# A change to a kernel

A Trainium2 kernel in raw Bass. Each change is traced through the code before it is run; then its result is given, and at the end why.

## The inputs

The reference program's inputs, by name, type and shape:

~~~text
x: float32 [16, 128, 128]
ctx_1024: float32 [16, 128, 128]
L0_xattn_igate_w: float32 [8, 384]
L0_xattn_igate_b: float32 [8]
L0_xattn_fgate_w: float32 [8, 384]
L0_xattn_fgate_b: float32 [8]
L0_xattn_ln_scale: float32 [128]
L0_ffn_k0: bool [256, 512]
L0_ffn_k1: bool [512, 512]
L0_ffn_k2: bool [512, 128]
L0_ffn_s0: float32 []
L0_ffn_s1: float32 []
L0_ffn_s2: float32 []
~~~

## The kernel

This version passes the check below. Parts that the changes do not touch are left out, as marked.

~~~python
from contextlib import ExitStack
import concourse.bass as bass
from concourse import mybir
F32 = mybir.dt.float32
F16 = mybir.dt.float16
BF16 = mybir.dt.bfloat16
U8 = mybir.dt.uint8
ALU = mybir.AluOpType
ACT = mybir.ActivationFunctionType
B, S, D = 16, 128, 128
NH = 8
DH = D // NH
GB = 4
NG = B // GB
FG = 2
NF = B // FG
FFN_LAG = 5
SLOTS = B + FFN_LAG + 2
F = 512
FT = F // 128
FU = 2
ACT_HEADS = 2
FB = 3
LAST = 2 * FT // FU
VW = 32
ONE = DH
TOK = FG * S
XR = 3 * GB
LN_EPS = 1e-5
EPS = 1e-6
LOWEST = -3.0e38
DIRECT = GB
NEVER = 1e30
QK_SCALE = 1.0 / DH ** 0.5
X2_SCALE = 2.0 ** 12
W0_SCALE = 2.0 ** -4
W1_SCALE = 2.0 ** -9
OUT_SCALE = 8.0 / (X2_SCALE * W0_SCALE * W1_SCALE)
def ffn_of_slot(n):
    f, r = divmod(n - FFN_LAG, FG)
    early, late = (([(f - 1, 3)], [(f, 0), (f, 1)]), ([(f - 1, LAST)], [(f, 2)]))[r]
    return tuple([(i, m) for i, m in part if 0 <= i < NF] for part in (early, late))
SUMS = [at for n in range(SLOTS) for part in ffn_of_slot(n) for at in part]
HIDDEN_SUMS = [at for at in SUMS if at[1] < LAST]
def sums_to(f, m):
    return SUMS.index((f, m)) + 1
def hidden_to(f, m):
    return HIDDEN_SUMS.index((f, m)) + 1
def xattn_ffn(nc, x, ctx_in, igate_w, igate_b, fgate_w, fgate_b, ln_scale, k0, k1, k2, s0, s1, s2, running_max, out):
    with ExitStack() as stack:
        def sb(name, shape, dt=F32):
            return stack.enter_context(nc.sbuf_tensor(name, shape, dt))
        def ps(name, shape, dt=F32):
            return stack.enter_context(nc.psum_tensor(name, shape, dt))
        def sem(name):
            return stack.enter_context(nc.semaphore(name))
        ident = sb("ident", [128, 128])
        ident16 = sb("ident16", [128, 128], F16)
# ... lines 59 to 62 left out
        gate_b = sb("gate_b", [128, 3])
        lns = sb("lns", [128, D])
        ident_b = sb("ident_b", [128, 128], BF16)
        above = sb("above", [128, S], BF16)
# ... lines 67 to 80 left out
        mv_q = sb("mv_q", [128, GB, 2])
        ve_q = sb("ve_q", [128, GB])
        rs_q = sb("rs_q", [128, GB])
        qcT = sb("qcT", [128, 2, GB, 2, S])
        q_heads = sb("q_heads", [128, 2, GB, NH // 2, S])
        f_drop = sb("f_drop", [128, S])
        f_abs = sb("f_abs", [128, S])
        f_exp = sb("f_exp", [128, S])
        f_ln = sb("f_ln", [128, S])
        cumf = sb("cumf", [128, S])
        a_row = sb("a_row", [128, S])
        max_row = sb("max_row", [128, 2, S])
# ... lines 93 to 95 left out
        maxb = sb("maxb", [128, 2, GB, NH, S])
        dmat = sb("dmat", [128, 2, NH, S])
        cmat = sb("cmat", [128, 2, NH, S])
# ... lines 99 to 109 left out
        ve_x = sb("ve_x", [128, 2])
        rs_x = sb("rs_x", [128, 2])
        x2 = sb("x2", [128, 2, D])
        x2p = sb("x2p", [128, 2, 2, D], F16)
        x2T = sb("x2T", [128, 2, 2, TOK], F16)
        h1 = sb("h1", [128, FT, 2, TOK], F16)
        h2 = sb("h2", [128, FT, 2, TOK], F16)
        outb = sb("outb", [128, 2, FG, D])
        pG = ps("pG", [128, 4, S])
        pS = ps("pS", [128, NH, S])
        pO = ps("pO", [128, 4, S])
        pX = ps("pX", [128, 2 * TOK], F32)
        pF = [ps(f"pF{i}", [128, 2, TOK], F32) for i in range(FB)]
        ctx_loaded = [sem(f"ctx_loaded{g}") for g in range(NG)]
        x_loaded = [sem(f"x_loaded{g}") for g in range(NG)]
# ... lines 125 to 142 left out
        turned_out = sem("turned_out")
# ... lines 144 to 150 left out
        am_taken = sem("am_taken")
# ... lines 152 to 155 left out
        heads_spread = [sem(f"heads_spread{p}") for p in range(2)]
        scores_ready = sem("scores_ready")
        exp_ready = sem("exp_ready")
        direct_spread = sem("direct_spread")
        c_ready = sem("c_ready")
        pv_ready = sem("pv_ready")
        oT_ready = sem("oT_ready")
        o_turned = sem("o_turned")
# ... lines 164 to 171 left out
        x2_high = sem("x2_high")
        x2_low = sem("x2_low")
        x2_turned = sem("x2_turned")
        x2T_ready = sem("x2T_ready")
        ffn_sums = sem("ffn_sums")
        ffn_high = sem("ffn_high")
        ffn_low = sem("ffn_low")
        out_ready = sem("out_ready")
# ... lines 180 to 183 left out
        def group_rows(dram, g):
            return dram[GB * g:GB * (g + 1)].rearrange("b s d -> s b d")
        def ffn_place(f, m):
            return pF[SUMS.index((f, m)) % FB][:, :]
        def direct_place(n, half):
            bank = 2 * (n % 2) + half
            if bank == FB:
                return pX[:, :].rearrange("p (h s) -> p h s", s=S)
            return pF[bank][:, :].rearrange("p a (h s) -> p (a h) s", s=S)
        def turn_place(g, part):
            if g == 1:
                return pS[:, 0:4] if part == 1 else pS[:, 4:8]
            return pG[:, :]
        def am_place(g):
            return pO[:, 2:4] if g == 0 else pG[:, 2:4]
        x2_turn = pX[:, :].bitcast(F16).rearrange("p (w e t) -> p w e t", w=2, e=2)
        def hidden(f, m, part):
            tile = FU * m % FT
            return (h1 if m < LAST // 2 else h2)[:, tile:tile + FU, part]
        def spread_head(queue, g, h):
            queue.dma_start(q_heads[DH * h:DH * (h + 1), g % 2, :, h % 4],
                            qcT[DH * h:DH * (h + 1), g % 2, :, 0]).then_inc(heads_spread[g % 2], 16)
        def store(sp, f):
            sp.wait_ge(out_ready, f + 1)
            sp.dma_start(out[FG * f:FG * (f + 1)].rearrange("b s d -> s b d"),
                         outb[:, f % 2]).then_inc(out_stored[f % 2], 16)
        block = stack.enter_context(nc.Block())
        @block.sync
        def _(sp):
            def load_x(g):
                sp.dma_start(xs[:, GB * g:GB * (g + 1)], group_rows(x, g)).then_inc(x_loaded[g], 16)
            def load_ctx(g):
                sp.dma_start(cs_in[:, GB * g:GB * (g + 1)], group_rows(ctx_in, g)).then_inc(ctx_loaded[g], 16)
            load_x(0)
            for n, bias in enumerate((igate_b, fgate_b)):
# ... lines 219 to 236 left out
            for g in range(1, NG):
                p = g % 2
                sp.wait_ge(max_ready, g + 1)
                sp.dma_start(running_max[g], max_row[:, p, :]).then_inc(max_stored, 16)
                sp.wait_ge(max_stored, 16 * g)
                if g >= 3:
                    sp.wait_ge(exp_ready, GB * (g - 1))
                for j in range(GB):
                    sp.dma_start(maxb[:, p, j], running_max[g:g + 1, 32 * j:32 * j + NH].broadcast_to(
                        [128, NH, S])).then_inc(max_spread[p][j], 16)
# ... lines 247 to 250 left out
            for p in range(2):
                sp.wait_ge(out_stored[p], 16 * (NF // 2))
        @block.tensor
        def _(pe):
            def turn(g, part):
                if part == 1:
                    pe.wait_ge(ctx_loaded[g], 16)
                    if g >= 2:
                        pe.wait_ge(am_taken, g)
                else:
                    pe.wait_ge(xn_ready, GB * (g + 1))
                    if g != 1:
                        pe.wait_ge(turned_out, 2 * g + 1)
                for n in range(GB * g, GB * (g + 1)):
                    last = pe.transpose(turn_place(g, part)[:, n % GB], cs_in[:, n] if part == 1 else xn[:, n % (2 * GB)], ident[:, :])
                last.then_inc(turned, 1)
            def gates(g):
                if g == 0:
                    pe.wait_ge(gatew_ready, 1)
                pe.wait_ge(turned_out, 2 * (g + 1))
                for n in range(2):
                    for part, w in enumerate((wq, wkv)):
                        for j in range(GB):
                            last = pe.matmul(pG[32 * j:32 * j + VW, n], w[:, n, :], qcT[:, g % 2, j, part],
                                             start=(part == 0), stop=(part == 1))
                last.then_inc(gates_ready, 1)
            def turn_a(g):
                pe.wait_ge(a_ready, g + 1)
                if g >= 1:
                    pe.wait_ge(am_taken, g)
                pe.transpose(am_place(g)[:, 0], a_row[:, :], ident[:, :]).then_inc(am_turned, 1)
            def turn_m(g):
                pe.wait_ge(m_ready, g + 1)
                if g == 0:
                    pe.wait_ge(aT_ready, 1)
                pe.transpose(am_place(g)[:, 1], m_row[:, :], ident[:, :]).then_inc(am_turned, 1)
            def bar(n):
                if n >= 2:
                    pe.wait_ge(exp_ready, n - 1)
                for half in range(2):
                    pe.matmul(direct_place(n, half), ident_b[:, :], above[:, :].unsqueeze(1).broadcast_to([128, 4, S]),
                              start=True, stop=False)
            def spread_max(batches, half):
                pe.wait_ge(max_ready, 1)
                for i in range(4):
                    h = 4 * half + i
                    for n in batches:
                        rows = slice(32 * n, 32 * (n + 1))
                        last = pe.matmul(direct_place(n, half)[:, i],
                                         ident[rows, 32 * n + h:32 * n + h + 1].broadcast_to([32, 128]),
                                         max_row[rows, 0], start=False, stop=(i == 3))
                last.then_inc(direct_spread, 1)
            def bar_and_spread(n):
                bar(n)
                for half in range(2):
                    spread_max((n,), half)
            def scores(n):
                g, j = divmod(n, GB)
                if n == 0:
                    pe.wait_ge(turned_out, 4)
                if j == 0:
                    pe.wait_ge(heads_spread[g % 2], 16 * NH * (g // 2 + 1))
                for half in range(2):
                    if n >= 1:
                        pe.wait_ge(c_ready, 2 * (n - 1) + half + 1)
                    rows = slice(64 * half, 64 * (half + 1))
                    pe.matmul(pS[:, 4 * half:4 * half + 4].rearrange("p h s -> p (h s)"), qcT[rows, g % 2, j, 1],
                              q_heads[rows, g % 2, j].rearrange("p h s -> p (h s)"),
                              start=True, stop=True).then_inc(scores_ready, 1)
            def weigh(n):
                pe.wait_ge(vals_ready, n + 1)
                if n == 0:
                    pe.wait_ge(am_taken, 1)
                else:
                    pe.wait_ge(o_read, n)
                for half in range(2):
                    pe.wait_ge(c_ready, 2 * n + half + 1)
                    for i in range(4):
                        h = 4 * half + i
                        last = pe.matmul(pO[32 * i:32 * i + VW, half], vals[:, n // GB % 2, n % GB, h],
                                         cmat[:, n % 2, h], start=True, stop=True)
                last.then_inc(pv_ready, 1)
            def turn_o(n):
                pe.wait_ge(oT_ready, n + 1)
                for half in range(2):
                    last = pe.transpose(pO[:, 2 + half], oT[:, n % 2, half], ident[:, :])
                last.then_inc(o_turned, 1)
            def turn_x2(n):
                f, j = divmod(n, FG)
                if j == 0 and f >= 2:
                    pe.wait_ge(x2T_ready, f - 1)
                pe.wait_ge(x2_high, n + 1)
                pe.wait_ge(x2_low, n + 1)
                for part in range(2):
                    last = pe.transpose(x2_turn[:, f % 2, part, S * j:S * (j + 1)], x2p[:, n % 2, part], ident16[:, :])
                last.then_inc(x2_turned, 1)
            def ffn(f, m):
                at = SUMS.index((f, m))
                if at >= FB:
                    f_before, m_before = SUMS[at - FB]
                    if m_before == LAST:
                        pe.wait_ge(out_ready, f_before + 1)
                    else:
                        pe.wait_ge(ffn_low, hidden_to(f_before, m_before))
                bank = ffn_place(f, m)
                if m == LAST:
                    for j in range(FG):
                        for k in range(FT):
                            if j == 0 and k % FU == 0:
                                pe.wait_ge(ffn_low, hidden_to(f, LAST // 2 + k // FU))
                            for part in range(2):
                                last = pe.matmul(bank[:, 0, D * j:D * (j + 1)], h2[:, k, part, S * j:S * (j + 1)],
                                                 w2[:, k], start=(k == 0 and part == 0),
                                                 stop=(k == FT - 1 and part == 1))
                    last.then_inc(ffn_sums, 1)
                    return
                for u in range(FU):
                    tile = (FU * m + u) % FT
                    columns = slice(128 * tile, 128 * (tile + 1))
                    if m < LAST // 2:
                        if m == 0:
                            pe.wait_ge(w02_ready, 2)
                            pe.wait_ge(x2T_ready, f + 1)
                        for part in range(2):
                            last = pe.matmul(bank[:, u], w0[:, columns], x2T[:, f % 2, part],
                                             start=(part == 0), stop=(part == 1))
                    else:
                        pe.wait_ge(w1_ready, 2)
                        for k in range(FT):
                            if u == 0 and k % FU == 0:
                                pe.wait_ge(ffn_low, hidden_to(f, k // FU))
                            for part in range(2):
                                last = pe.matmul(bank[:, u], w1[:, k, columns], h1[:, k, part],
                                                 start=(k == 0 and part == 0), stop=(k == FT - 1 and part == 1))
                last.then_inc(ffn_sums, 1)
            def keep_busy(products):
                for _ in range(products):
                    pe.matmul(pF[FB - 1][:, 0, 0:128], ident[:, :], ident[:, :], start=True, stop=True)
            pe.wait_ge(ident_ready, 1)
            keep_busy(8)
            pe.wait_ge(consts_ready, 1)
# ... lines 392 to 395 left out
            for j in range(GB):
                last = pe.matmul(pF[0][32 * j:32 * j + VW, 0, 6 * NH:6 * NH + 2], ident[0:NH, 0:VW], bias_in[:, :], start=True, stop=True)
            last.then_inc(gatew_turned, 1)
            turn(0, 1)
            keep_busy(8)
            turn(0, 0)
            keep_busy(2)
            gates(0)
            turn(1, 1)
            keep_busy(4)
            bar(0)
            bar(1)
            turn(1, 0)
            turn_a(0)
            spread_max((0, 1), 0)
            spread_max((0, 1), 1)
            turn_m(0)
            gates(1)
            scores(0)
            bar_and_spread(2)
            for n in range(SLOTS):
                g, k = divmod(n, GB)
                prepare = n < B and g + 1 < NG
                early, late = ffn_of_slot(n)
                if prepare and k == 0 and n > 0:
                    gates(g + 1)
                if 0 < n < B:
                    scores(n)
                if prepare and (k == 1 and g > 0):
                    turn_a(g + 1)
                    turn_m(g + 1)
                if k == 3 and g + 2 < NG:
                    turn(g + 2, 1)
                if 0 <= n - 1 < B:
                    weigh(n - 1)
                if n == 1:
                    turn_a(1)
                    turn_m(1)
                if 0 <= n - 4 < B:
                    turn_x2(n - 4)
                if k == 3 and g + 2 < NG:
                    turn(g + 2, 0)
                for f, m in early:
                    ffn(f, m)
                if 0 <= n - 1 < B:
                    turn_o(n - 1)
                if n == 1:
                    bar_and_spread(3)
                for f, m in late:
                    ffn(f, m)
        @block.scalar
        def _(act):
            own = [0]
            def step(ins):
                own[0] += 1
                ins.then_inc(act_own, 1)
                act.wait_ge(act_own, own[0])
            def turn_out(g, part):
                act.wait_ge(turned, 2 * g + 2 - part)
                if part == 1 and g >= 2:
                    act.wait_ge(scores_ready, 2 * GB * (g - 1))
                act.copy(qcT[:, g % 2, :, part], turn_place(g, part)).then_inc(turned_out, 1)
            def gate_logs(g):
                act.wait_ge(gates_ready, g + 1)
                if g >= 1:
                    act.wait_ge(a_ready, g)
                step(act.activation(f_abs[:, :], pG[:, 1], ACT.Abs, bias=gate_b[:, 1:2]))
                act.activation(f_drop[:, :], pG[:, 1], ACT.Relu, bias=gate_b[:, 2:3], scale=-1.0)
                step(act.activation(f_exp[:, :], f_abs[:, :], ACT.Exp, scale=-1.0))
                act.activation(f_ln[:, :], f_exp[:, :], ACT.Ln, bias=1.0).then_inc(f_ln_ready, 1)
            def ffn_weights_1(part):
                act.wait_ge(ffns_ready, 1)
                act.wait_ge(ffnw_loaded, 16 * 3)
                rows = slice(2 * part, 2 * part + 2)
                act.activation(w1[:, rows, :], k1_in[:, rows, :], ACT.Identity, bias=s_work[:, 6:7],
                               scale=s_work[:, 5:6]).then_inc(w1_ready, 1)
            def em_row(g):
                return em[:, g % 2].rearrange("p j h -> p (j h)")
            def take_a(g):
                act.wait_ge(am_turned, 1 if g == 0 else 2 * g + 2)
                act.copy(aT[:, g % 2].rearrange("p j h -> p (j h)"), am_place(g)[:, 0]).then_inc(aT_ready, 1)
            def take_m(g):
                act.wait_ge(am_turned, 2 * g + 2)
                if g >= 2:
                    act.wait_ge(o_read, GB * (g - 1))
                act.activation(em_row(g), am_place(g)[:, 1], ACT.Exp, scale=-1.0).then_inc(am_taken, 1)
            def em_guard(g):
                act.wait_ge(am_taken, g + 1)
                act.activation(em_row(g), em_row(g), ACT.Copy, bias=EPS).then_inc(am_ready, 1)
            def decay(n, heads):
                if n >= B:
                    return
                g, j = divmod(n, GB)
                if n < DIRECT:
                    act.wait_ge(direct_spread, 2 * max(n - 1, 0) + heads[0] // 4 + 1)
                if heads[0] == 0:
                    act.wait_ge(aT_ready, g + 1)
                    if n >= DIRECT:
                        act.wait_ge(masked, n - DIRECT + 1)
                    if n >= 2:
                        act.wait_ge(c_ready, 2 * (n - 1))
                for h in heads:
                    source = direct_place(n, h // 4)[:, h % 4] if n < DIRECT else maxb[:, g % 2, j, h]
                    last = act.activation(dmat[:, n % 2, h], source, ACT.Exp,
                                          bias=aT[:, g % 2, j, h:h + 1], scale=-1.0)
                if heads[-1] == NH - 1:
                    last.then_inc(exp_ready, 1)
            def take_o(n):
                act.wait_ge(pv_ready, n + 1)
                if n >= 2:
                    act.wait_ge(o_turned, n - 1)
                act.copy(oT[:, n % 2], pO[:, 0:2]).then_inc(oT_ready, 1)
            def take_x2T(f):
                act.wait_ge(x2_turned, FG * (f + 1))
                if f >= 2:
                    act.wait_ge(ffn_sums, sums_to(f - 2, LAST // 2 - 1))
                act.copy(x2T[:, f % 2], x2_turn[:, f % 2]).then_inc(x2T_ready, 1)
            def x2_take_high(n):
                act.wait_ge(x2_ready, n + 1)
                if n >= 2:
                    act.wait_ge(x2_turned, n - 1)
                act.copy(x2p[:, n % 2, 0], x2[:, n % 2]).then_inc(x2_high, 1)
            def high(f, m):
                if m == LAST:
                    return
                act.wait_ge(ffn_sums, sums_to(f, m))
                act.activation(hidden(f, m, 0), ffn_place(f, m), ACT.Relu).then_inc(ffn_high, 1)
            act.preload_act_table_set("natural_log_exp_and_others")
            act.dma_start(cs_in[:, 0:GB], group_rows(ctx_in, 0)).then_inc(ctx_loaded[0], 16)
            act.dma_start(gate_rows[0:NH, :], igate_w).then_inc(gatew_loaded, 16)
            act.dma_start(gate_rows[NH:2 * NH, :], fgate_w).then_inc(gatew_loaded, 16)
            act.dma_start(lns[:, :], ln_scale.rearrange("(a d) -> a d", a=1).broadcast_to([128, D])).then_inc(lns_loaded, 16)
            for i, s in enumerate((s0, s1, s2)):
                act.dma_start(s_in[:, i:i + 1], s.rearrange("(a d) -> a d", a=1).broadcast_to([128, 1])).then_inc(ffns_loaded, 16)
# ... lines 530 to 546 left out
            for n in range(SLOTS):
# ... lines 548 to 554 left out
                    take_a(g + 1)
                    take_m(g + 1)
                    em_guard(g + 1)
                if k == 3 and g + 2 < NG:
                    turn_out(g + 2, 1)
                if 0 <= n - 1 < B:
                    take_o(n - 1)
                if (n - FFN_LAG) % FG == 0 and 0 <= n - FFN_LAG < B:
                    take_x2T((n - FFN_LAG) // FG)
                if k == 3 and g + 2 < NG:
                    turn_out(g + 2, 0)
                if n == 2:
                    take_a(1)
                    take_m(1)
# ... lines 569 to 578 left out
        def _(dve):
            own = [0]
            def mark(ins):
                own[0] += 1
                ins.then_inc(dve_own, 1)
                return own[0]
            def step(ins):
                dve.wait_ge(dve_own, mark(ins))
            def q_statistics(n):
                if n >= B:
                    return None
                if n % GB == 0:
                    dve.wait_ge(x_loaded[n // GB], 16)
                return mark(dve.bn_stats(st_q[:, n % GB], xs[:, n]))
# ... lines 593 to 599 left out
            def norm_q(n):
# ... lines 601 to 606 left out
                dve.tensor_scalar(xn[:, n % (2 * GB)], xs[:, n], mv_q[:, n % GB, 0:1], rs_q[:, n % GB:n % GB + 1],
                                  ALU.subtract, ALU.mult).then_inc(xn_ready, 1)
            def gate_scans(g):
                dve.wait_ge(f_ln_ready, g + 1)
                step(dve.tensor_tensor_scan(cumf[:, :], f_drop[:, :], f_ln[:, :], 0.0, ALU.add, ALU.add))
                if g >= 1:
                    dve.wait_ge(am_turned, 2 * g)
                dve.scalar_tensor_tensor(out=a_row[:, :], in0=pG[:, 0], scalar=gate_b[:, 0:1], in1=cumf[:, :],
                                         op0=ALU.add, op1=ALU.add).then_inc(a_ready, 1)
                dve.wait_ge(a_ready, g + 1)
                if g == 2:
                    dve.wait_ge(direct_spread, 6)
                if g >= 3:
                    dve.wait_ge(max_stored, 16 * (g - 2))
                dve.tensor_tensor_scan(max_row[:, g % 2], a_row[:, :], a_row[:, :], LOWEST,
                                       ALU.max, ALU.max).then_inc(max_ready, 1)
                dve.wait_ge(max_ready, g + 1)
                dve.tensor_tensor(m_row[:, :], max_row[:, g % 2], cumf[:, :], ALU.subtract).then_inc(m_ready, 1)
            def make_c(n):
                dve.wait_ge(exp_ready, n + 1)
                if n >= 2:
                    dve.wait_ge(pv_ready, n - 1)
                for half in range(2):
                    part = slice(4 * half, 4 * half + 4)
                    dve.wait_ge(scores_ready, 2 * n + half + 1)
                    dve.scalar_tensor_tensor(out=cmat[:, n % 2, part].rearrange("p h s -> p (h s)"),
                                             in0=pS[:, part].rearrange("p h s -> p (h s)"), scalar=QK_SCALE,
                                             in1=dmat[:, n % 2, part].rearrange("p h s -> p (h s)"),
                                             op0=ALU.mult, op1=ALU.mult).then_inc(c_ready, 1)
            def by_head(n):
                return pO[:, 2:4].rearrange("p a (i v) -> p (a i) v", v=VW)
            def normalizer_1(n):
                dve.wait_ge(o_turned, n + 1)
                dve.wait_ge(am_ready, n // GB + 1)
                return mark(dve.scalar_tensor_tensor(out=den[:, n % 2], in0=by_head(n)[:, :, ONE], scalar=EPS,
                                                     in1=em[:, n // GB % 2, n % GB, 0:NH],
                                                     op0=ALU.subtract, op1=ALU.max, reverse0=True))
            def normalizer_2(n, before):
                dve.wait_ge(dve_own, before)
                return mark(dve.scalar_tensor_tensor(out=den[:, n % 2], in0=by_head(n)[:, :, ONE], scalar=EPS,
                                                     in1=den[:, n % 2], op0=ALU.add, op1=ALU.max))
            def normalizer_3(n, before):
                dve.wait_ge(dve_own, before)
                return mark(dve.reciprocal(den[:, n % 2], den[:, n % 2]))
            def head_out(n, before):
                dve.wait_ge(dve_own, before)
                dve.tensor_tensor(hatt[:, n % 2].rearrange("p (h d) -> p h d", d=DH), by_head(n)[:, :, 0:DH],
                                  den[:, n % 2].unsqueeze(2).broadcast_to([128, NH, DH]), ALU.mult).then_inc(o_read, 1)
            def h_statistics(n):
                dve.wait_ge(o_read, n + 1)
                return mark(dve.bn_stats(st_h[:, n % 2], hatt[:, n % 2]))
            def h_moments(n, before):
                dve.wait_ge(dve_own, before)
                dve.bn_aggr(mv_h[:, n % 2], st_h[:, n % 2]).then_inc(h_stats, 1)
            def h_centred(n):
                if n == 0:
                    dve.wait_ge(lns_loaded, 16)
                dve.wait_ge(h_stats, n + 1)
                dve.scalar_tensor_tensor(out=hsc[:, n % 2], in0=hatt[:, n % 2], scalar=mv_h[:, n % 2, 0:1],
                                         in1=lns[:, :], op0=ALU.subtract, op1=ALU.mult).then_inc(h_centre, 1)
# ... lines 667 to 675 left out
            def x_statistics(n):
                dve.wait_ge(x1_ready, n + 1)
                return mark(dve.bn_stats(st_x[:, n % 2], x1[:, n % XR]))
            def x_moments(n, before):
                dve.wait_ge(dve_own, before)
                dve.bn_aggr(mv_x[:, n % 2], st_x[:, n % 2]).then_inc(x_stats, 1)
# ... lines 682 to 704 left out
            def ffn_weights_0_2():
                dve.wait_ge(ffnw_loaded, 16 * 3)
                step(dve.tensor_tensor(w0[:, :], k0_in[:, 0], k0_in[:, 1], ALU.subtract))
                dve.wait_ge(ffns_ready, 1)
                dve.tensor_scalar(w0[:, :], w0[:, :], s_work[:, 4:5], None, ALU.mult).then_inc(w02_ready, 1)
                dve.tensor_scalar(w2[:, :, :], k2_in[:, :, :], 2.0, 1.0, ALU.mult, ALU.subtract).then_inc(w02_ready, 1)
            def gate_cols(part):
                return pF[0][0:D, 0, 2 * NH * part:2 * NH * (part + 1)].rearrange("p (n h) -> p n h", n=2)
# ... lines 713 to 722 left out
            def norm_group(g):
                for n in range(GB * g, GB * (g + 1)):
                    norm_q(n)
# ... lines 726 to 780 left out
        def _(pool):
            own = [0]
            def step(ins):
                own[0] += 1
                ins.then_inc(pool_own, 1)
                pool.wait_ge(pool_own, own[0])
            def rstd(dst, var, work, scale):
                step(pool.tensor_scalar(work, var, LN_EPS, scale, ALU.add, ALU.mult))
                return pool.tensor_tensor(dst, work, minus_half[:, :], ALU.pow)
# ... lines 790 to 826 left out
                rstd(rs_x[:, e:e + 1], mv_x[:, e, 1:2], ve_x[:, e:e + 1], X2_SCALE ** -2).then_inc(x_rstd, 1)
            def x2_take_low(n):
                pool.wait_ge(x2_high, n + 1)
                pool.tensor_tensor(x2p[:, n % 2, 1], x2[:, n % 2], x2p[:, n % 2, 0], ALU.subtract).then_inc(x2_low, 1)
            def ffn_scalars():
                pool.wait_ge(ffns_loaded, 16 * 3)
                step(pool.tensor_scalar(s_work[:, 0:2], s_in[:, 0:2], 0.0, 2.0, ALU.is_ge, ALU.mult))
                step(pool.tensor_scalar(s_work[:, 0:2], s_work[:, 0:2], 1.0, None, ALU.subtract))
                step(pool.tensor_tensor(s_work[:, 2:4], s_work[:, 0:2], s_in[:, 0:2], ALU.mult))
                step(pool.tensor_scalar(s_work[:, 4:5], s_work[:, 0:1], W0_SCALE, None, ALU.mult))
                step(pool.tensor_scalar(s_work[:, 5:6], s_work[:, 1:2], 2.0 * W1_SCALE, None, ALU.mult))
                step(pool.tensor_scalar(s_work[:, 6:7], s_work[:, 1:2], -W1_SCALE, None, ALU.mult))
                step(pool.tensor_tensor(s_work[:, 7:8], s_work[:, 2:3], s_work[:, 3:4], ALU.mult))
                step(pool.tensor_tensor(s_work[:, 7:8], s_work[:, 7:8], s_in[:, 2:3], ALU.mult))
                pool.tensor_scalar(s_work[:, 7:8], s_work[:, 7:8], OUT_SCALE, None, ALU.mult).then_inc(ffns_ready, 1)
# ... lines 842 to 873 left out
_INS = ['x', 'ctx_1024', 'L0_xattn_igate_w', 'L0_xattn_igate_b', 'L0_xattn_fgate_w', 'L0_xattn_fgate_b',
        'L0_xattn_ln_scale', 'L0_ffn_k0', 'L0_ffn_k1', 'L0_ffn_k2', 'L0_ffn_s0', 'L0_ffn_s1', 'L0_ffn_s2']
def kernel(**inputs):
# ... lines 877 to 881 left out
    for name in _INS:
        a = np.ascontiguousarray(inputs[name])
        arrays[f"in_{name}"] = a
        args.append(nc.dram_tensor(f"in_{name}", a.shape, mybir.dt.from_np(a.dtype), kind="ExternalInput").ap())
    running_max = nc.dram_tensor("running_max", [NG, 128, S], F32, kind="Internal").ap()
    out = nc.dram_tensor("out", [B, S, D], F32, kind="ExternalOutput").ap()
# ... lines 888 to 891 left out
~~~

## The check

Each version is built for the chip and then run in the instruction-level simulator with its race detector on. The run must end, and the outputs must be finite and agree with the reference within bounds. A version can fail by a data race, a semaphore race, a deadlock, NaN or inf, wrong values, a read of memory that it has not written, or a refusal by the build. The simulator fills memory that was never written with NaN and refuses most reads of bytes that still belong to an earlier tile.

## Change 1, to the kernel above

~~~diff
--- before.py
+++ after.py
@@ -30,6 +30,9 @@
 EPS = 1e-6
 LOWEST = -3.0e38
 DIRECT = GB
+QT = 4
+G3_PAIR = 1
+QH = NH // QT
 NEVER = 1e30
 QK_SCALE = 1.0 / DH ** 0.5
 X2_SCALE = 2.0 ** 12
@@ -42,6 +45,8 @@
     return tuple([(i, m) for i, m in part if 0 <= i < NF] for part in (early, late))
 SUMS = [at for n in range(SLOTS) for part in ffn_of_slot(n) for at in part]
 HIDDEN_SUMS = [at for at in SUMS if at[1] < LAST]
+def opens_pair(n):
+    return (n - FFN_LAG) % FG == 0 and 0 <= n - FFN_LAG < B
 def sums_to(f, m):
     return SUMS.index((f, m)) + 1
 def hidden_to(f, m):
@@ -81,8 +86,8 @@
         mv_q = sb("mv_q", [128, GB, 2])
         ve_q = sb("ve_q", [128, GB])
         rs_q = sb("rs_q", [128, GB])
-        qcT = sb("qcT", [128, 2, GB, 2, S])
-        q_heads = sb("q_heads", [128, 2, GB, NH // 2, S])
+        qcT = sb("qcT", [128, 3, GB, 2, S])
+        q_heads = sb("q_heads", [128, 2, GB, QH, S])
         f_drop = sb("f_drop", [128, S])
         f_abs = sb("f_abs", [128, S])
         f_exp = sb("f_exp", [128, S])
@@ -110,15 +115,13 @@
         ve_x = sb("ve_x", [128, 2])
         rs_x = sb("rs_x", [128, 2])
         x2 = sb("x2", [128, 2, D])
-        x2p = sb("x2p", [128, 2, 2, D], F16)
+        x2p = sb("x2p", [128, 2 * FG, 2, D], F16)
         x2T = sb("x2T", [128, 2, 2, TOK], F16)
         h1 = sb("h1", [128, FT, 2, TOK], F16)
         h2 = sb("h2", [128, FT, 2, TOK], F16)
         outb = sb("outb", [128, 2, FG, D])
-        pG = ps("pG", [128, 4, S])
-        pS = ps("pS", [128, NH, S])
+        pS = ps("pS", [128, QT, 4, S])
         pO = ps("pO", [128, 4, S])
-        pX = ps("pX", [128, 2 * TOK], F32)
         pF = [ps(f"pF{i}", [128, 2, TOK], F32) for i in range(FB)]
         ctx_loaded = [sem(f"ctx_loaded{g}") for g in range(NG)]
         x_loaded = [sem(f"x_loaded{g}") for g in range(NG)]
@@ -157,6 +160,7 @@
         scores_ready = sem("scores_ready")
         exp_ready = sem("exp_ready")
         direct_spread = sem("direct_spread")
+        direct_read = sem("direct_read")
         c_ready = sem("c_ready")
         pv_ready = sem("pv_ready")
         oT_ready = sem("oT_ready")
@@ -184,25 +188,28 @@
         def group_rows(dram, g):
             return dram[GB * g:GB * (g + 1)].rearrange("b s d -> s b d")
         def ffn_place(f, m):
-            return pF[SUMS.index((f, m)) % FB][:, :]
-        def direct_place(n, half):
-            bank = 2 * (n % 2) + half
-            if bank == FB:
-                return pX[:, :].rearrange("p (h s) -> p h s", s=S)
-            return pF[bank][:, :].rearrange("p a (h s) -> p (a h) s", s=S)
+            return pF[{0: 1, 1: 0, 2: 1, 3: 2, LAST: 2}[m]][:, :]
+        def whole(bank):
+            return bank[:, :].rearrange("p a (h s) -> p (a h) s", s=S)
+        def direct_place(n, h):
+            return whole(pF[h // 4])[:, h % 4]
         def turn_place(g, part):
             if g == 1:
-                return pS[:, 0:4] if part == 1 else pS[:, 4:8]
-            return pG[:, :]
+                return pS[:, 1 - part]
+            return whole(pF[{(0, 1): 1, (0, 0): 2}.get((g, part), 1 - part)])
+        def gate_place(g):
+            return whole(pF[0 if g == 3 else 2])[:, 0:2]
         def am_place(g):
-            return pO[:, 2:4] if g == 0 else pG[:, 2:4]
-        x2_turn = pX[:, :].bitcast(F16).rearrange("p (w e t) -> p w e t", w=2, e=2)
+            if g == 0:
+                return pO[:, 2:4]
+            return whole(pF[0 if g == 3 else 2])[:, 2:4]
+        x2_turn = pF[0][:, 0].bitcast(F16).rearrange("p (e t) -> p e t", e=2)
         def hidden(f, m, part):
             tile = FU * m % FT
             return (h1 if m < LAST // 2 else h2)[:, tile:tile + FU, part]
         def spread_head(queue, g, h):
-            queue.dma_start(q_heads[DH * h:DH * (h + 1), g % 2, :, h % 4],
-                            qcT[DH * h:DH * (h + 1), g % 2, :, 0]).then_inc(heads_spread[g % 2], 16)
+            queue.dma_start(q_heads[DH * h:DH * (h + 1), g % 2, :, h % QH],
+                            qcT[DH * h:DH * (h + 1), g % 3, :, 0]).then_inc(heads_spread[g % 2], 16)
         def store(sp, f):
             sp.wait_ge(out_ready, f + 1)
             sp.dma_start(out[FG * f:FG * (f + 1)].rearrange("b s d -> s b d"),
@@ -240,7 +247,7 @@
                 sp.dma_start(running_max[g], max_row[:, p, :]).then_inc(max_stored, 16)
                 sp.wait_ge(max_stored, 16 * g)
                 if g >= 3:
-                    sp.wait_ge(exp_ready, GB * (g - 1))
+                    sp.wait_ge(exp_ready, GB * (g - 2))
                 for j in range(GB):
                     sp.dma_start(maxb[:, p, j], running_max[g:g + 1, 32 * j:32 * j + NH].broadcast_to(
                         [128, NH, S])).then_inc(max_spread[p][j], 16)
@@ -255,12 +262,12 @@
             def turn(g, part):
                 if part == 1:
                     pe.wait_ge(ctx_loaded[g], 16)
-                    if g >= 2:
-                        pe.wait_ge(am_taken, g)
                 else:
                     pe.wait_ge(xn_ready, GB * (g + 1))
-                    if g != 1:
-                        pe.wait_ge(turned_out, 2 * g + 1)
+                if g == 2:
+                    pe.wait_ge(direct_read, 2 * DIRECT - part)
+                if g == 3:
+                    pe.wait_ge(turned_out, 2 * g - part)
                 for n in range(GB * g, GB * (g + 1)):
                     last = pe.transpose(turn_place(g, part)[:, n % GB], cs_in[:, n] if part == 1 else xn[:, n % (2 * GB)], ident[:, :])
                 last.then_inc(turned, 1)
@@ -268,10 +275,14 @@
                 if g == 0:
                     pe.wait_ge(gatew_ready, 1)
                 pe.wait_ge(turned_out, 2 * (g + 1))
+                if g == 2:
+                    pe.wait_ge(am_taken, 2)
+                if g == 3:
+                    pe.wait_ge(ffn_low, hidden_to(G3_PAIR, 1))
                 for n in range(2):
                     for part, w in enumerate((wq, wkv)):
                         for j in range(GB):
-                            last = pe.matmul(pG[32 * j:32 * j + VW, n], w[:, n, :], qcT[:, g % 2, j, part],
+                            last = pe.matmul(gate_place(g)[32 * j:32 * j + VW, n], w[:, n, :], qcT[:, g % 3, j, part],
                                              start=(part == 0), stop=(part == 1))
                 last.then_inc(gates_ready, 1)
             def turn_a(g):
@@ -284,39 +295,36 @@
                 if g == 0:
                     pe.wait_ge(aT_ready, 1)
                 pe.transpose(am_place(g)[:, 1], m_row[:, :], ident[:, :]).then_inc(am_turned, 1)
-            def bar(n):
-                if n >= 2:
-                    pe.wait_ge(exp_ready, n - 1)
-                for half in range(2):
-                    pe.matmul(direct_place(n, half), ident_b[:, :], above[:, :].unsqueeze(1).broadcast_to([128, 4, S]),
-                              start=True, stop=False)
-            def spread_max(batches, half):
+            def bar(n, half):
+                if n >= 1:
+                    pe.wait_ge(direct_read, 2 * (n - 1) + half + 1)
+                pe.matmul(whole(pF[half]), ident_b[:, :], above[:, :].unsqueeze(1).broadcast_to([128, 4, S]),
+                          start=True, stop=False)
+            def spread_max(n, half):
                 pe.wait_ge(max_ready, 1)
-                for i in range(4):
-                    h = 4 * half + i
-                    for n in batches:
-                        rows = slice(32 * n, 32 * (n + 1))
-                        last = pe.matmul(direct_place(n, half)[:, i],
-                                         ident[rows, 32 * n + h:32 * n + h + 1].broadcast_to([32, 128]),
-                                         max_row[rows, 0], start=False, stop=(i == 3))
+                rows = slice(32 * n, 32 * (n + 1))
+                for h in range(4 * half, 4 * half + 4):
+                    last = pe.matmul(direct_place(n, h), ident[rows, 32 * n + h:32 * n + h + 1].broadcast_to([32, 128]),
+                                     max_row[rows, 0], start=False, stop=(h % 4 == 3))
                 last.then_inc(direct_spread, 1)
             def bar_and_spread(n):
-                bar(n)
                 for half in range(2):
-                    spread_max((n,), half)
+                    bar(n, half)
+                    spread_max(n, half)
             def scores(n):
                 g, j = divmod(n, GB)
                 if n == 0:
                     pe.wait_ge(turned_out, 4)
                 if j == 0:
                     pe.wait_ge(heads_spread[g % 2], 16 * NH * (g // 2 + 1))
-                for half in range(2):
-                    if n >= 1:
-                        pe.wait_ge(c_ready, 2 * (n - 1) + half + 1)
-                    rows = slice(64 * half, 64 * (half + 1))
-                    pe.matmul(pS[:, 4 * half:4 * half + 4].rearrange("p h s -> p (h s)"), qcT[rows, g % 2, j, 1],
-                              q_heads[rows, g % 2, j].rearrange("p h s -> p (h s)"),
-                              start=True, stop=True).then_inc(scores_ready, 1)
+                for q in range(QT):
+                    if n >= 1 and q % 2 == 0:
+                        pe.wait_ge(c_ready, 2 * (n - 1) + q // 2 + 1)
+                    rows = slice(32 * q, 32 * (q + 1))
+                    last = pe.matmul(pS[:, q, 0:QH].rearrange("p h s -> p (h s)"), qcT[rows, g % 3, j, 1],
+                                     q_heads[rows, g % 2, j].rearrange("p h s -> p (h s)"), start=True, stop=True)
+                    if q % 2 == 1:
+                        last.then_inc(scores_ready, 1)
             def weigh(n):
                 pe.wait_ge(vals_ready, n + 1)
                 if n == 0:
@@ -335,23 +343,30 @@
                 for half in range(2):
                     last = pe.transpose(pO[:, 2 + half], oT[:, n % 2, half], ident[:, :])
                 last.then_inc(o_turned, 1)
-            def turn_x2(n):
-                f, j = divmod(n, FG)
-                if j == 0 and f >= 2:
-                    pe.wait_ge(x2T_ready, f - 1)
-                pe.wait_ge(x2_high, n + 1)
-                pe.wait_ge(x2_low, n + 1)
-                for part in range(2):
-                    last = pe.transpose(x2_turn[:, f % 2, part, S * j:S * (j + 1)], x2p[:, n % 2, part], ident16[:, :])
+            def turn_x2(f):
+                pe.wait_ge(x2_low, FG * (f + 1))
+                if f == 0:
+                    pe.wait_ge(turned_out, 7)
+                else:
+                    pe.wait_ge(ffn_low, hidden_to(f - 1, 1))
+                if f == G3_PAIR + 1:
+                    pe.wait_ge(am_taken, NG)
+                for j in range(FG):
+                    for part in range(2):
+                        last = pe.transpose(x2_turn[:, part, S * j:S * (j + 1)], x2p[:, (FG * f + j) % (2 * FG), part],
+                                            ident16[:, :])
                 last.then_inc(x2_turned, 1)
             def ffn(f, m):
-                at = SUMS.index((f, m))
-                if at >= FB:
-                    f_before, m_before = SUMS[at - FB]
-                    if m_before == LAST:
-                        pe.wait_ge(out_ready, f_before + 1)
+                if m == 0:
+                    if f == 0:
+                        pe.wait_ge(turned_out, 8)
                     else:
-                        pe.wait_ge(ffn_low, hidden_to(f_before, m_before))
+                        pe.wait_ge(ffn_low, hidden_to(f - 1, 2))
+                if m == 3:
+                    if f == 0:
+                        pe.wait_ge(am_taken, 3)
+                    else:
+                        pe.wait_ge(out_ready, f)
                 bank = ffn_place(f, m)
                 if m == LAST:
                     for j in range(FG):
@@ -385,7 +400,7 @@
                 last.then_inc(ffn_sums, 1)
             def keep_busy(products):
                 for _ in range(products):
-                    pe.matmul(pF[FB - 1][:, 0, 0:128], ident[:, :], ident[:, :], start=True, stop=True)
+                    pe.matmul(pS[:, QT - 1, 0], ident[:, :], ident[:, :], start=True, stop=True)
             pe.wait_ge(ident_ready, 1)
             keep_busy(8)
             pe.wait_ge(consts_ready, 1)
@@ -403,44 +418,50 @@
             gates(0)
             turn(1, 1)
             keep_busy(4)
-            bar(0)
-            bar(1)
+            bar(0, 0)
+            bar(0, 1)
             turn(1, 0)
             turn_a(0)
-            spread_max((0, 1), 0)
-            spread_max((0, 1), 1)
+            spread_max(0, 0)
+            spread_max(0, 1)
             turn_m(0)
             gates(1)
             scores(0)
-            bar_and_spread(2)
+            bar_and_spread(1)
             for n in range(SLOTS):
                 g, k = divmod(n, GB)
                 prepare = n < B and g + 1 < NG
                 early, late = ffn_of_slot(n)
-                if prepare and k == 0 and n > 0:
-                    gates(g + 1)
+                if n == GB:
+                    gates(2)
                 if 0 < n < B:
                     scores(n)
                 if prepare and (k == 1 and g > 0):
                     turn_a(g + 1)
                     turn_m(g + 1)
-                if k == 3 and g + 2 < NG:
-                    turn(g + 2, 1)
+                if n == 3:
+                    turn(2, 1)
                 if 0 <= n - 1 < B:
                     weigh(n - 1)
                 if n == 1:
                     turn_a(1)
                     turn_m(1)
-                if 0 <= n - 4 < B:
-                    turn_x2(n - 4)
-                if k == 3 and g + 2 < NG:
-                    turn(g + 2, 0)
+                if n in (1, 2):
+                    bar_and_spread(n + 1)
+                if n == 3:
+                    turn(2, 0)
+                if n == 2 * GB:
+                    gates(3)
+                if n == 4:
+                    turn(3, 1)
+                if opens_pair(n):
+                    turn_x2((n - FFN_LAG) // FG)
+                if n == 5:
+                    turn(3, 0)
                 for f, m in early:
                     ffn(f, m)
                 if 0 <= n - 1 < B:
                     turn_o(n - 1)
-                if n == 1:
-                    bar_and_spread(3)
                 for f, m in late:
                     ffn(f, m)
         @block.scalar
@@ -452,15 +473,15 @@
                 act.wait_ge(act_own, own[0])
             def turn_out(g, part):
                 act.wait_ge(turned, 2 * g + 2 - part)
-                if part == 1 and g >= 2:
-                    act.wait_ge(scores_ready, 2 * GB * (g - 1))
-                act.copy(qcT[:, g % 2, :, part], turn_place(g, part)).then_inc(turned_out, 1)
+                if g == 3:
+                    act.wait_ge(scores_ready, 2 * GB)
+                act.copy(qcT[:, g % 3, :, part], turn_place(g, part)).then_inc(turned_out, 1)
             def gate_logs(g):
                 act.wait_ge(gates_ready, g + 1)
                 if g >= 1:
                     act.wait_ge(a_ready, g)
-                step(act.activation(f_abs[:, :], pG[:, 1], ACT.Abs, bias=gate_b[:, 1:2]))
-                act.activation(f_drop[:, :], pG[:, 1], ACT.Relu, bias=gate_b[:, 2:3], scale=-1.0)
+                step(act.activation(f_abs[:, :], gate_place(g)[:, 1], ACT.Abs, bias=gate_b[:, 1:2]))
+                act.activation(f_drop[:, :], gate_place(g)[:, 1], ACT.Relu, bias=gate_b[:, 2:3], scale=-1.0)
                 step(act.activation(f_exp[:, :], f_abs[:, :], ACT.Exp, scale=-1.0))
                 act.activation(f_ln[:, :], f_exp[:, :], ACT.Ln, bias=1.0).then_inc(f_ln_ready, 1)
             def ffn_weights_1(part):
@@ -487,7 +508,7 @@
                     return
                 g, j = divmod(n, GB)
                 if n < DIRECT:
-                    act.wait_ge(direct_spread, 2 * max(n - 1, 0) + heads[0] // 4 + 1)
+                    act.wait_ge(direct_spread, 2 * n + heads[0] // 4 + 1)
                 if heads[0] == 0:
                     act.wait_ge(aT_ready, g + 1)
                     if n >= DIRECT:
@@ -495,10 +516,12 @@
                     if n >= 2:
                         act.wait_ge(c_ready, 2 * (n - 1))
                 for h in heads:
-                    source = direct_place(n, h // 4)[:, h % 4] if n < DIRECT else maxb[:, g % 2, j, h]
+                    source = direct_place(n, h) if n < DIRECT else maxb[:, g % 2, j, h]
                     last = act.activation(dmat[:, n % 2, h], source, ACT.Exp,
                                           bias=aT[:, g % 2, j, h:h + 1], scale=-1.0)
-                if heads[-1] == NH - 1:
+                if n < DIRECT:
+                    last.then_inc(direct_read, 1)
+                elif heads[-1] == NH - 1:
                     last.then_inc(exp_ready, 1)
             def take_o(n):
                 act.wait_ge(pv_ready, n + 1)
@@ -506,15 +529,15 @@
                     act.wait_ge(o_turned, n - 1)
                 act.copy(oT[:, n % 2], pO[:, 0:2]).then_inc(oT_ready, 1)
             def take_x2T(f):
-                act.wait_ge(x2_turned, FG * (f + 1))
+                act.wait_ge(x2_turned, f + 1)
                 if f >= 2:
                     act.wait_ge(ffn_sums, sums_to(f - 2, LAST // 2 - 1))
-                act.copy(x2T[:, f % 2], x2_turn[:, f % 2]).then_inc(x2T_ready, 1)
+                act.copy(x2T[:, f % 2], x2_turn).then_inc(x2T_ready, 1)
             def x2_take_high(n):
                 act.wait_ge(x2_ready, n + 1)
-                if n >= 2:
-                    act.wait_ge(x2_turned, n - 1)
-                act.copy(x2p[:, n % 2, 0], x2[:, n % 2]).then_inc(x2_high, 1)
+                if n >= 2 * FG:
+                    act.wait_ge(x2_turned, n // FG - 1)
+                act.copy(x2p[:, n % (2 * FG), 0], x2[:, n % 2]).then_inc(x2_high, 1)
             def high(f, m):
                 if m == LAST:
                     return
@@ -555,14 +578,18 @@
                     take_a(g + 1)
                     take_m(g + 1)
                     em_guard(g + 1)
-                if k == 3 and g + 2 < NG:
-                    turn_out(g + 2, 1)
+                if n == 3:
+                    turn_out(2, 1)
                 if 0 <= n - 1 < B:
                     take_o(n - 1)
-                if (n - FFN_LAG) % FG == 0 and 0 <= n - FFN_LAG < B:
+                if opens_pair(n):
                     take_x2T((n - FFN_LAG) // FG)
-                if k == 3 and g + 2 < NG:
-                    turn_out(g + 2, 0)
+                if n == 3:
+                    turn_out(2, 0)
+                if n == 4:
+                    turn_out(3, 1)
+                if n == 5:
+                    turn_out(3, 0)
                 if n == 2:
                     take_a(1)
                     take_m(1)
@@ -611,11 +638,11 @@
                 step(dve.tensor_tensor_scan(cumf[:, :], f_drop[:, :], f_ln[:, :], 0.0, ALU.add, ALU.add))
                 if g >= 1:
                     dve.wait_ge(am_turned, 2 * g)
-                dve.scalar_tensor_tensor(out=a_row[:, :], in0=pG[:, 0], scalar=gate_b[:, 0:1], in1=cumf[:, :],
+                dve.scalar_tensor_tensor(out=a_row[:, :], in0=gate_place(g)[:, 0], scalar=gate_b[:, 0:1], in1=cumf[:, :],
                                          op0=ALU.add, op1=ALU.add).then_inc(a_ready, 1)
                 dve.wait_ge(a_ready, g + 1)
                 if g == 2:
-                    dve.wait_ge(direct_spread, 6)
+                    dve.wait_ge(direct_spread, 2 * DIRECT)
                 if g >= 3:
                     dve.wait_ge(max_stored, 16 * (g - 2))
                 dve.tensor_tensor_scan(max_row[:, g % 2], a_row[:, :], a_row[:, :], LOWEST,
@@ -623,15 +650,18 @@
                 dve.wait_ge(max_ready, g + 1)
                 dve.tensor_tensor(m_row[:, :], max_row[:, g % 2], cumf[:, :], ALU.subtract).then_inc(m_ready, 1)
             def make_c(n):
-                dve.wait_ge(exp_ready, n + 1)
+                if n < DIRECT:
+                    dve.wait_ge(direct_read, 2 * n + 2)
+                else:
+                    dve.wait_ge(exp_ready, n - DIRECT + 1)
                 if n >= 2:
                     dve.wait_ge(pv_ready, n - 1)
                 for half in range(2):
                     part = slice(4 * half, 4 * half + 4)
                     dve.wait_ge(scores_ready, 2 * n + half + 1)
-                    dve.scalar_tensor_tensor(out=cmat[:, n % 2, part].rearrange("p h s -> p (h s)"),
-                                             in0=pS[:, part].rearrange("p h s -> p (h s)"), scalar=QK_SCALE,
-                                             in1=dmat[:, n % 2, part].rearrange("p h s -> p (h s)"),
+                    dve.scalar_tensor_tensor(out=cmat[:, n % 2, part].rearrange("p (q h) s -> p q (h s)", h=QH),
+                                             in0=pS[:, QH * half:QH * half + QH, 0:QH].rearrange("p q h s -> p q (h s)"), scalar=QK_SCALE,
+                                             in1=dmat[:, n % 2, part].rearrange("p (q h) s -> p q (h s)", h=QH),
                                              op0=ALU.mult, op1=ALU.mult).then_inc(c_ready, 1)
             def by_head(n):
                 return pO[:, 2:4].rearrange("p a (i v) -> p (a i) v", v=VW)
@@ -827,7 +857,7 @@
                 rstd(rs_x[:, e:e + 1], mv_x[:, e, 1:2], ve_x[:, e:e + 1], X2_SCALE ** -2).then_inc(x_rstd, 1)
             def x2_take_low(n):
                 pool.wait_ge(x2_high, n + 1)
-                pool.tensor_tensor(x2p[:, n % 2, 1], x2[:, n % 2], x2p[:, n % 2, 0], ALU.subtract).then_inc(x2_low, 1)
+                pool.tensor_tensor(x2p[:, n % (2 * FG), 1], x2[:, n % 2], x2p[:, n % (2 * FG), 0], ALU.subtract).then_inc(x2_low, 1)
             def ffn_scalars():
                 pool.wait_ge(ffns_loaded, 16 * 3)
                 step(pool.tensor_scalar(s_work[:, 0:2], s_in[:, 0:2], 0.0, 2.0, ALU.is_ge, ALU.mult))
~~~

### Trace

**Step 1. The hunks in order.**
- Constants QT=4, QH=2, G3_PAIR=1; `opens_pair`.
- qcT grows to 3 slots; q_heads has 2 heads per group slot.
- x2p has 4 slots. pG and pX go; pS becomes [QT,4,S]. New semaphore `direct_read`.
- Places: ffn m0/m2 on pF1, m1 on pF0, m3/LAST on pF2; direct on pF0/pF1; turns, gates, am and x2 turns on pF banks.
- sp: the `exp_ready` bound drops to GB*(g-2).
- PE: new waits in turn, gates, turn_x2 and ffn; bar per half; scores in quarters; keep_busy on pS; turn(3) moves to slots 4 and 5, gates(2)/(3) to 4 and 8.
- ACT: turn_out, gate_logs, decay, take_x2T, x2_take_high follow; turn(3) is read in slots 4 and 5.
- DVE: gate_scans, make_c; Pool: x2_take_low.

**Step 2. Space.** pS is 4·4·128·4 = 8192 B, four banks. pO is one bank, and each pF is 2·256·4 = 2048 B, so three banks. The total is eight, the full 16 KiB. qcT grows by 4 KiB, q_heads shrinks by 4 KiB, x2p grows by 1 KiB; small growth.

**Step 3. Quartered scores.** Head h lives at rows 16h, so rows 32q to 32q+31 hold heads 2q and 2q+1, stored at h % 2. Each quarter writes its own bank `pS[:, q, 0:QH]`, so different row tiles do not share a bank. q=0 waits for c_ready 2(n-1)+1, q=2 for 2(n-1)+2. DVE reads quarters 0,1 after the first scores_ready; the increment sits on q=1, and the Trainium skill's TensorE page states that matmuls complete in program order. The zeroing of q_heads is out of view. This part is consistent.

**Step 4. Direct path.** direct_spread now counts 2n+half+1, and direct_read rises after each decay half. bar(1,0) waits for 1, bar(1,1) for 2, bar(3,1) for 6. The make_c waits are 2n+2 for n<4 and n-3 for exp_ready later. The sp bound for g=3 is exp_ready 4, batches 4..7, the readers of maxb slot 1. The numbers agree.

**Step 5. Bank pF2 at the start.** turn(0,0) uses it; gates(0) waits for turned_out 2. gates(1) follows turn_a(0), whose a_ready 1 comes after the gate reads. turn_a(1) waits for a_ready 2, gates(2) for am_taken 2, and ffn(0,3) for am_taken 3. Each reuse has its wait.

**Step 6. Banks pF0 and pF1.** turn(2,1) waits for direct_read 7, turn(2,0) for 8. turn(3,1) waits for turned_out 5, turn(3,0) for 6. turn_x2(0) waits for turned_out 7; ffn(0,0) for turned_out 8 and x2T_ready 1, which also frees pF0 for ffn(0,1). ffn(0,2) on pF1 begins with the wait `hidden_to(f, k // FU)` at k=0, covering ffn(0,0). turn_x2(1) waits for ffn_low of (0,1). ffn(1,0) waits for ffn_low of (0,2). These close, with low's own wait on high out of view.

**Step 7. Does q_heads keep its protection?** turn_out(3) formerly waited for scores_ready 16; it now waits for 8. q_heads still has two slots, and scores(6) and (7) come after turn(3,0) in slot 5. For group 2 the PE order scores(3) then turn(2,1) protects it. For group 3 protection depends on where spread_heads is called and on what it waits for; those lines are left out. This remains open.

**Step 8. Does turn(3,0) in slot 5 get its inputs?** It waits for xn_ready 16. When DVE calls norm_q for group 3 is left out. If that happens in slots 6 or 7 it could hang. No printed line decides it.

**Step 9. Bank pF2 between m=3 and LAST.** The old generic rule waited on `SUMS[at - FB]`, the earlier user of the bank. The new waits exist only under `if m == 0` and `if m == 3`. The map is `3: 2, LAST: 2`, so ffn(f,3) and ffn(f,LAST) use the same bank consecutively. The readers of ffn(f,3) are high's `act.activation(hidden(f, m, 0), ffn_place(f, m), ACT.Relu)` and low, which is hidden.

Does LAST wait for them before its first write? In LAST, j=0, k=0 gives `hidden_to(f, LAST // 2 + k // FU)` = hidden_to(f, 2). The matmuls k=0 and k=1 then write pF2[:,0,0:128], the first with start=True. Only k=2 waits for hidden_to(f, 3). The wait arrives four matmuls late.

**Step 10. Can another wait cover it?** For f=0, LAST is in slot 8, after gates(3), which waits for hidden_to(1,1) = 6; (0,3) is number 4, so that pair is covered. For f=1, LAST is in slot 10; scores(10) and weigh(9) wait for c_ready and o_read, which may order it, depending on hidden DVE order.

For f=7: slot 21 has r=0 with f=8, so early = [(7,3)] and late is empty. Slot 22 has early = [(7,LAST)]. There `n < B`, `n - 1 < B`, opens_pair and all turns are false. PE therefore issues ffn(7,3), then ffn(7,LAST) with nothing between. Its only wait before writing is ffn_low of (7,2), number 31; (7,3) is number 32. high(7,3) can start only after the ffn_sums increment of (7,3), and nothing makes PE hold back for its read.

**Step 11. What the overlap is.** ACT reads all of pF2, including columns 0..127 of u=0, while PE overwrites them. The Trainium skill's PSUM page says that a TensorE write and a ScalarE or VectorE access of one bank and quadrant together is a collision, and may give wrong data. The engines are ordered only by semaphores, so this is an unordered pair on every schedule. f=6 is similar: slot 20 follows slot 19 with only hidden_to(6,2) waited for by ffn(7,0).

**Step 12. x2p and the other waits, briefly.** x2_take_high(4) waits for x2_turned 1, which frees slots 0 and 1. LAST to the next m=3 waits `out_ready, f`. Both hold.

**Step 13. Weighing.** The lost bank wait between ffn(f,3) and ffn(f,LAST) is certain in the tail on the printed lines. The q_heads reuse would be the same class of fault if real. The norm timing could hang first, but rests on unseen lines. The forecast is a data race on PSUM bank pF2.

Verdict before the run: it fails with a data race (chance of passing: 6 in 100).

### Result

The version failed with a data race.

~~~text
PsumBankConflict: PSUM bank conflict (core 0): PE WRITE(pF2) and the earlier Activation READ(pF2) both use PSUM bank 7, partitions 0-31, and nothing orders them: the earlier instruction is Activation instruction #161 and engine PE is only synchronized with Activation instructions through #152.
Prior Instruction I-1611 : ACT Activation wait:S[ffn_sums]>=9 out=[dt.float16@h2_set+1024:[[2048, 128], [512, 2], [1, 256]]] in=[dt.float32@pF2_set:[[512, 128], [1, 512]], 0, 1, 0] func=ActivationFunctionType.Relu  update:S[ffn_high]++1
Current Instruction I-741 :  PE Matmult wait:S[ffn_low]>=7 out=[dt.float32@pF2_set:[[512, 128], [1, 128]]] in=[dt.float16@w2_set:[[512, 128], [1, 128]], dt.float16@h2_set:[[2048, 128], [1, 128]]] start_tensor_calc=True stop_tensor_calc=False tile_size=(128, 128) tile_position=(0, 0) 
~~~

## Trying a fix

Steps 9 and 10 found this. `ffn_sums` 9 is `(1, 3)`, whose Activation read of pF2 fills h2 at tile 2; the PE write waiting for `ffn_low` 7, `hidden_to(1, 2)`, is `ffn(1, LAST)`. A repair must wait for 8, `hidden_to(1, 3)`, before its first matmul.

~~~diff
--- before.py
+++ after.py
@@ -370,4 +370,5 @@
                 bank = ffn_place(f, m)
                 if m == LAST:
+                    pe.wait_ge(ffn_low, hidden_to(f, LAST - 1))
                     for j in range(FG):
                         for k in range(FT):
~~~

PE now holds every write of `ffn(f, LAST)` until low of `(f, 3)` is done, which likely follows high's read. The tail pair in slots 21 and 22 is covered too. No new deadlock arises, since k=2 already waited for the same count with no increment between, and space is unchanged. The printed bank waits recount correctly elsewhere. The remaining risk is a later fault in unseen lines, such as the q_heads spread; it weighs little. Chance of passing: 88 in 100.

The patched version passed the check.

The run confirms that waiting for `ffn_low` of (f, 3) before LAST's first write closes the fault; it was not run on a chip. This cures it. The first four matmuls can no longer overlap the low part of (f, 3), but the shared bank forces that. The k=0 and k=2 waits in the loop are now redundant. That low follows high's read was a guess at left-out lines, which the passing run bears out.

## Why change 1 failed

The deciding rule comes from the Trainium skill's PSUM page: a TensorE write and a ScalarE read of one bank and quadrant must be ordered. Before the change, `SUMS[at - FB]` made LAST wait for its bank's previous user. That page reports status 1004 and wrong read data on collision, so a chip is exposed; not run there.

The trace in hindsight. Steps 9 and 10 decided it. Step 2 is false: for "q_heads shrinks by 4 KiB" the shrink is 2·4·2·128·4 = 8192 B, so 8 KiB, and its "small growth" is a net shrink of 3 KiB for the three tensors. Step 1's "turns, gates, am and x2 turns on pF banks" is too wide: `turn_place` keeps group 1 on pS, and `am_place` keeps group 0 on pO. Step 1's "gates(2)/(3) to 4 and 8" is no slot move; the old loop issued them there too. Step 11's "only hidden_to(6,2) waited for by ffn(7,0)" omits `x2T_ready` >= 8 and `w02_ready` >= 2. Step 10 left f=1 to hidden DVE order; the message shows that pair unordered. The doubts of steps 7 and 8 rested on left-out lines. The patched version leaves the code of both as it was, so the simulator met neither fault there.

To carry over. When a rotating bank rule is replaced by a fixed map, check for each pair of consecutive users of a bank that some wait before the second's first write covers the first's last read. A data wait placed inside the k loop may come after that write.
